# A change to a kernel

A Trainium2 kernel in raw Bass. Each change is traced through the code before it is run; then its result is given, and at the end why.

## The inputs

From the reference program:

~~~python
kernel_name = 'mk_adaln_ffn_d1_seqx_r4_8b305b'
~~~

The reference program's inputs, by name, type and shape:

~~~text
x: float32 [128, 64, 1024]
cond_128: float32 [128, 128]
L0_cond_W0: float32 [128, 128]
L0_cond_b0: float32 [128]
L0_cond_W1: float32 [128, 128]
L0_cond_b1: float32 [128]
L0_cond_W2: float32 [128, 8]
L0_cond_b2: float32 [8]
L0_cond_weight: float32 [8, 64, 64, 1]
L0_cond_bias_k: float32 [8, 64]
L0_ffn_base_W: float32 [1024, 1024]
L0_ffn_router_W: float32 [8, 1024]
L0_ffn_lora_A: float32 [8, 1024, 16]
L0_ffn_lora_B: float32 [8, 16, 1024]
~~~

## The kernel

This version passes the check below.

~~~python
import concourse.bass as bass
from concourse import mybir
from contextlib import ExitStack
def adaln_ffn_kernel(nc, x, cond, w0, b0, w1, b1, w2, b2, weight, bias_k, base_w, router_w, lora_a, lora_b, out):
    f32, f32r = mybir.dt.float32, mybir.dt.float32r
    ALU, ACT, AX = mybir.AluOpType, mybir.ActivationFunctionType, mybir.AxisListType
    B, C, D = x.shape
    P = 128
    PAR = P // C
    NT = B // PAR
    NC = D // P
    K = weight.shape[0]
    E, _, R = lora_a.shape
    ER = E * R
    NW = D + ER + E
    LW = ER + E
    SCALING = 32 / 16
    BANK = 512
    HALF = NC // 2
    XR = 4
    WS = 4
    TOP = 2
    OG = BANK // NT
    x_t = x.rearrange("(t b) c d -> t (b c) d", b=PAR)
    out_t = out.rearrange("(t b) c d -> t (b c) d", b=PAR)
    bias_dram = nc.dram_tensor("bias_rows", [NT, PAR * C], f32)
    ctx = ExitStack()
    with ctx:
        def sb(name, shape, dt=f32):
            return ctx.enter_context(nc.sbuf_tensor(name, shape, dt))
        def sem(name):
            return ctx.enter_context(nc.semaphore(name))
        w_hi = sb("w_hi", [P, NC, NW], f32r)
        w_lo = sb("w_lo", [P, NC, NW], f32r)
        lb_hi = sb("lb_hi", [ER, D], f32r)
        lb_lo = sb("lb_lo", [ER, D], f32r)
        agg = sb("agg", [P, NT, C])
        x_sb = sb("x_sb", [P, XR, D])
        bias_sb = sb("bias_sb", [P, XR, P])
        x_hi = sb("x_hi", [P, 2, D], f32r)
        x_lo = sb("x_lo", [P, 2, D], f32r)
        a_raw = sb("a_raw", [P, XR, P])
        a_hi = sb("a_hi", [P, 2, P], f32r)
        a_lo = sb("a_lo", [P, 2, P], f32r)
        y_sum = sb("y_sum", [P, 2, BANK])
        y_hi = sb("y_hi", [P, 2, D], f32r)
        y_lo = sb("y_lo", [P, 2, D], f32r)
        out_sb = sb("out_sb", [P, 2, D])
        logits = sb("logits", [P, E])
        neg_max = sb("neg_max", [P, 1])
        beats = sb("beats", [P, E, 2 * E])
        ties = sb("ties", [P, E, E])
        earlier = sb("earlier", [P, E, E])
        rank = sb("rank", [P, E])
        chosen = sb("chosen", [P, E])
        exps = sb("exps", [P, E])
        picked = sb("picked", [P, E])
        total = sb("total", [P, 1])
        inv_total = sb("inv_total", [P, 1])
        gate = sb("gate", [P, E])
        mid = sb("mid", [P, ER])
        mid_hi = sb("mid_hi", [ER, P], f32r)
        mid_lo = sb("mid_lo", [ER, P], f32r)
        w_stage = sb("w_stage", [P, WS, D])
        la_raw = sb("la_raw", [P, NC, E, R])
        lb_raw = out_sb[:, 0, :]
        rw_raw = out_sb[0:E, 1, :]
        mixk = sb("mixk", [K, C, C])
        ident = sb("ident", [P, P])
        cond_sb = sb("cond_sb", [P, P])
        cond_t = sb("cond_t", [P, P])
        w0_sb, w1_sb = sb("w0_sb", [P, P]), sb("w1_sb", [P, P])
        w2_sb = sb("w2_sb", [P, K])
        b0_sb, b1_sb = sb("b0_sb", [P, 1]), sb("b1_sb", [P, 1])
        b2_sb = sb("b2_sb", [P, K])
        h1, h2 = sb("h1", [P, P]), sb("h2", [P, P])
        att = sb("att", [P, K])
        att_nm = sb("att_nm", [P, 1])
        att_sum = sb("att_sum", [P, 1])
        att_t = sb("att_t", [K, B])
        bk_sb = sb("bk_sb", [K, C])
        bias_rows = sb("bias_rows_sb", [B, C])
        acc = [[ctx.enter_context(nc.psum_tensor(f"acc{s}{h}", [P, BANK], f32)) for h in range(2)] for s in range(2)]
        side = [ctx.enter_context(nc.psum_tensor(f"side{s}", [P, BANK], f32)) for s in range(2)]
        y_ps = [ctx.enter_context(nc.psum_tensor(f"y_ps{h}", [P, BANK], f32)) for h in range(2)]
        MT = 256
        cond_in, mlp_in, mix_in, rw_in, la_in, lb_in = (sem(n) for n in (
            "cond_in", "mlp_in", "mix_in", "rw_in", "la_in", "lb_in"))
        w_in = [sem(f"w_in{s}") for s in range(WS)]
        zeros_set, consts_set = sem("zeros_set"), sem("consts_set")
        cond_on_pe, cond_t_ready = sem("cond_on_pe"), sem("cond_t_ready")
        mlp_mm, mlp_act, att_step, att_exp = sem("mlp_mm"), sem("mlp_act"), sem("att_step"), sem("att_exp")
        att_tr, att_t_ready, bias_mm, bias_ready, bias_out = (sem(n) for n in (
            "att_tr", "att_t_ready", "bias_mm", "bias_ready", "bias_out"))
        w_tr, w_hi_set, w_lo_set = sem("w_tr"), sem("w_hi_set"), sem("w_lo_set")
        rw_tr, rw_hi_set, rw_lo_set = sem("rw_tr"), sem("rw_hi_set"), sem("rw_lo_set")
        la_hi_set, la_lo_set, lb_hi_set, lb_lo_set = (sem(n) for n in (
            "la_hi_set", "la_lo_set", "lb_hi_set", "lb_lo_set"))
        agg_mm, agg_even, agg_odd = sem("agg_mm"), sem("agg_even"), sem("agg_odd")
        x_in = [sem(f"x_in{s}") for s in range(XR)]
        mix_w_in = [sem(f"mix_w_in{s}") for s in range(XR)]
        MIX_W = 16 * (PAR + 1)
        x_hi_ready, x_lo_ready, a_hi_ready, a_lo_ready = (sem(n) for n in (
            "x_hi_ready", "x_lo_ready", "a_hi_ready", "a_lo_ready"))
        mixed, y_sum_ready, y_hi_ready, y_lo_ready = (sem(n) for n in (
            "mixed", "y_sum_ready", "y_hi_ready", "y_lo_ready"))
        main_done, route_step, exps_ready, mid_tr, mid_hi_ready, mid_lo_ready = (sem(n) for n in (
            "main_done", "route_step", "exps_ready", "mid_tr", "mid_hi_ready", "mid_lo_ready"))
        up_done, out_ready = sem("up_done"), sem("out_ready")
        out_stored = [sem(f"out_stored{s}") for s in range(2)]
        ROUTE = 12
        def from_tile(t, n):
            return t >= n if isinstance(t, int) else True
        def before_tile(t, n):
            return t < n if isinstance(t, int) else True
        def over_tiles(eng, body):
            for t in range(XR):
                body(t, t)
            with eng.Fori(1, NT // XR - 1) as i:
                for k in range(XR):
                    body(i * XR + k, k)
            for t in range(NT - XR, NT):
                body(t, t % XR)
        block = ctx.enter_context(nc.Block())
        @block.sync
        def _(sp):
            sp.dma_start(cond_sb[:, :], cond).then_inc(cond_in, 16)
            sp.dma_start(w0_sb[:, :], w0).then_inc(mlp_in, 16)
            sp.dma_start(w1_sb[:, :], w1).then_inc(mlp_in, 16)
            sp.dma_start(w2_sb[:, :], w2).then_inc(mlp_in, 16)
            sp.dma_start(b0_sb[:, :], b0.rearrange("(p a) -> p a", a=1)).then_inc(mlp_in, 16)
            sp.dma_start(b1_sb[:, :], b1.rearrange("(p a) -> p a", a=1)).then_inc(mlp_in, 16)
            sp.dma_start(b2_sb[:, :], b2.partition_broadcast(P)).then_inc(mlp_in, 16)
            sp.dma_start(mixk[:, :, :], weight.rearrange("k o i a -> k o (i a)")).then_inc(mix_in, 16)
            sp.dma_start(bk_sb[:, :], bias_k).then_inc(mix_in, 16)
            for g in range(D // P):
                if g >= WS:
                    sp.wait_ge(w_tr, 2 * (g - WS + 1))
                sp.dma_start(w_stage[:, g % WS, :], base_w[g * P:(g + 1) * P, :]).then_inc(w_in[g % WS], 16)
            def mixing_weights(t, k):
                for b in range(PAR):
                    part = slice(b * C, (b + 1) * C)
                    sp.dma_start(a_raw[part, k, part], agg[part, t, :]).then_inc(mix_w_in[k], 16)
                sp.dma_start(bias_sb[:, k, :], bias_dram[t, :].partition_broadcast(P)).then_inc(mix_w_in[k], 16)
            def load(t, k):
                sp.wait_ge(out_ready, 2 * (t - XR) + 2)
                sp.dma_start(x_sb[:, k, :], x_t[t, :, :]).then_inc(x_in[k], 16)
                mixing_weights(t, k)
            for k in range(XR):
                sp.dma_start(x_sb[:, k, :], x_t[k, :, :]).then_inc(x_in[k], 16)
            sp.wait_ge(bias_ready, 1)
            sp.dma_start(bias_dram.rearrange("t (b c) -> (t b) c", b=PAR), bias_rows[:, :]).then_inc(bias_out, 16)
            sp.wait_ge(bias_out, 16)
            sp.wait_ge(agg_even, C // OG)
            sp.wait_ge(agg_odd, C // OG)
            sp.wait_ge(zeros_set, 3)
            for k in range(XR):
                mixing_weights(k, k)
            with sp.Fori(1, NT // XR) as i:
                for k in range(XR):
                    load(i * XR + k, k)
        @block.gpsimd
        def _(pool):
            nc.gpsimd.memset(ident[:, :], 0.0).then_inc(zeros_set, 1)
            nc.gpsimd.memset(earlier[:, :, :], 1.0).then_inc(zeros_set, 1)
            nc.gpsimd.memset(a_raw[:, :, :], 0.0).then_inc(zeros_set, 1)
            pool.wait_ge(zeros_set, 3)
            nc.gpsimd.affine_select(out=ident[:, :], in_=ident[:, :], compare_op=ALU.not_equal, fill=1.0,
                                    base=0, pattern=[[-1, P]], channel_multiplier=1).then_inc(consts_set, 1)
            nc.gpsimd.affine_select(out=earlier[:, :, :], in_=earlier[:, :, :], compare_op=ALU.is_gt, fill=0.0,
                                    base=0, pattern=[[1, E], [-1, E]], channel_multiplier=0).then_inc(consts_set, 1)
            pool.wait_ge(la_in, 16 * NC)
            la_v = la_raw[:, :, :, :].rearrange("p c e r -> p c (e r)")
            nc.gpsimd.tensor_copy(w_hi[:, :, D:D + ER], la_v).then_inc(la_hi_set, 1)
            pool.wait_ge(la_hi_set, 1)
            nc.gpsimd.tensor_tensor(w_lo[:, :, D:D + ER], la_v, w_hi[:, :, D:D + ER].bitcast(f32),
                                    ALU.subtract).then_inc(la_lo_set, 1)
            pool.wait_ge(lb_in, 16)
            nc.gpsimd.tensor_copy(lb_hi[:, :], lb_raw[:, :]).then_inc(lb_hi_set, 1)
            pool.wait_ge(lb_hi_set, 1)
            nc.gpsimd.tensor_tensor(lb_lo[:, :], lb_raw[:, :], lb_hi[:, :].bitcast(f32),
                                    ALU.subtract).then_inc(lb_lo_set, 1)
        @block.tensor
        def _(pe):
            def transpose_w(g):
                pe.wait_ge(w_in[g % WS], 16 * (g // WS + 1))
                for h in range(2):
                    if g >= 2:
                        pe.wait_ge(w_lo_set, 2 * (g - 2) + h + 1)
                    for j in range(HALF):
                        c = h * HALF + j
                        last = nc.tensor.transpose(acc[g % 2][h][:, j * P:(j + 1) * P],
                                                   w_stage[:, g % WS, c * P:(c + 1) * P], ident[:, :])
                    last.then_inc(w_tr, 1)
            att_tb = att_t[:, :].rearrange("k (t b) -> k t b", b=PAR)
            def mixing_kernels(n):
                if n >= 2:
                    pe.wait_ge(agg_even, n - 1)
                    pe.wait_ge(agg_odd, n - 1)
                for j in range(OG):
                    for b in range(PAR):
                        last = nc.tensor.matmul(y_ps[n % 2][b * C:(b + 1) * C, j * NT:(j + 1) * NT],
                                                mixk[:, OG * n + j, :], att_tb[:, :, b], start=True, stop=True)
                last.then_inc(agg_mm, 1)
            pe.wait_ge(consts_set, 2)
            pe.wait_ge(cond_in, 16)
            nc.tensor.transpose(side[0][:, 0:P], cond_sb[:, :], ident[:, :]).then_inc(cond_on_pe, 1)
            transpose_w(0)
            pe.wait_ge(cond_t_ready, 1)
            pe.wait_ge(mlp_in, 16 * 6)
            nc.tensor.matmul(side[1][:, 0:P], w0_sb[:, :], cond_t[:, :], start=True, stop=True).then_inc(mlp_mm, 1)
            transpose_w(1)
            pe.wait_ge(mlp_act, 1)
            nc.tensor.matmul(side[0][:, 0:P], w1_sb[:, :], h1[:, :], start=True, stop=True).then_inc(mlp_mm, 1)
            transpose_w(2)
            pe.wait_ge(mlp_act, 2)
            nc.tensor.matmul(side[1][:, 0:K], h2[:, :], w2_sb[:, :], start=True, stop=True).then_inc(mlp_mm, 1)
            transpose_w(3)
            pe.wait_ge(att_step, 4)
            nc.tensor.transpose(side[0][0:K, 0:B], att[:, :], ident[:, :]).then_inc(att_tr, 1)
            pe.wait_ge(rw_in, 16)
            for c in range(NC):
                last = nc.tensor.transpose(side[1][:, c * E:(c + 1) * E], rw_raw[:, c * P:(c + 1) * P],
                                           ident[0:E, 0:E])
            last.then_inc(rw_tr, 1)
            pe.wait_ge(mix_in, 32)
            pe.wait_ge(att_t_ready, 1)
            nc.tensor.matmul(side[0][:, 0:C], att_t[:, :], bk_sb[:, :], start=True, stop=True).then_inc(bias_mm, 1)
            for n in range(C // OG):
                mixing_kernels(n)
                if n % 2 == 1:
                    transpose_w(4 + n // 2)
            def mix_chunk(t, k, c):
                s, h, j = k % 2, c // HALF, c % HALF
                if c == 0:
                    pe.wait_ge(x_hi_ready, t + 1)
                    pe.wait_ge(x_lo_ready, t + 1)
                    pe.wait_ge(a_hi_ready, t + 1)
                    pe.wait_ge(a_lo_ready, t + 1)
                if j == 0:
                    if isinstance(t, int) and t == 0:
                        pe.wait_ge(agg_even, C // OG)
                        pe.wait_ge(agg_odd, C // OG)
                    else:
                        pe.wait_ge(y_sum_ready, 2 * (t - 1) + h + 1)
                cols = slice(c * P, (c + 1) * P)
                o = y_ps[h][:, j * P:(j + 1) * P]
                nc.tensor.matmul(o, x_hi[:, s, cols], a_hi[:, s, :], start=True, stop=False)
                nc.tensor.matmul(o, x_hi[:, s, cols], a_lo[:, s, :], start=False, stop=False)
                last = nc.tensor.matmul(o, x_lo[:, s, cols], a_hi[:, s, :], start=False, stop=True)
                if j == HALF - 1:
                    last.then_inc(mixed, 1)
            def main_chunk(t, k, c):
                s = k % 2
                if c % HALF == 0:
                    pe.wait_ge(y_hi_ready, 2 * t + c // HALF + 1)
                    pe.wait_ge(y_lo_ready, 2 * t + c // HALF + 1)
                if c == 0 and from_tile(t, 2):
                    pe.wait_ge(out_ready, 2 * (t - 2) + 2)
                cols = slice(c * P, (c + 1) * P)
                groups = ((acc[s][0][:, :], slice(0, BANK), False), (acc[s][1][:, :], slice(BANK, 2 * BANK), False),
                          (side[s][:, 0:LW], slice(D, NW), True))
                for y, w, first, final in ((y_hi, w_hi, True, False), (y_hi, w_lo, False, False),
                                           (y_lo, w_hi, False, True)):
                    for o, wc, closes in groups:
                        last = nc.tensor.matmul(o, y[:, s, cols], w[:, c, wc], start=(c == 0 and first),
                                                stop=(closes and c == NC - 1 and final))
                if c == NC - 1:
                    last.then_inc(main_done, 1)
            def transpose_mid(t, k):
                pe.wait_ge(route_step, ROUTE * t + ROUTE)
                nc.tensor.transpose(side[k % 2][:, MT:MT + P], mid[:, :], ident[:, :]).then_inc(mid_tr, 1)
            def up(t, k):
                s = k % 2
                pe.wait_ge(mid_hi_ready, t + 1)
                pe.wait_ge(mid_lo_ready, t + 1)
                for m, w, final in ((mid_hi, lb_hi, False), (mid_hi, lb_lo, False), (mid_lo, lb_hi, True)):
                    for h in range(2):
                        last = nc.tensor.matmul(acc[s][h][:, :], m[:, :], w[:, h * BANK:(h + 1) * BANK],
                                                start=False, stop=final)
                last.then_inc(up_done, 1)
            for c in range(NC):
                mix_chunk(0, 0, c)
            pe.wait_ge(w_hi_set, 2 * NC)
            pe.wait_ge(w_lo_set, 2 * NC)
            pe.wait_ge(rw_hi_set, 1)
            pe.wait_ge(rw_lo_set, 1)
            pe.wait_ge(la_lo_set, 1)
            pe.wait_ge(lb_lo_set, 1)
            def tile(t, k):
                for c in range(NC):
                    main_chunk(t, k, c)
                    if before_tile(t, NT - 1):
                        mix_chunk(t + 1, (k + 1) % XR, c)
                    if c == 2 and from_tile(t, 1):
                        transpose_mid(t - 1, (k - 1) % XR)
                    if c == 4 and from_tile(t, 1):
                        up(t - 1, (k - 1) % XR)
            over_tiles(pe, tile)
            transpose_mid(NT - 1, (NT - 1) % XR)
            up(NT - 1, (NT - 1) % XR)
        @block.scalar
        def _(act):
            act.dma_start(rw_raw[:, :], router_w).then_inc(rw_in, 16)
            for c in range(NC):
                act.dma_start(la_raw[:, c, :, :],
                              lora_a[:, c * P:(c + 1) * P, :].rearrange("e p r -> p e r")).then_inc(la_in, 16)
            act.dma_start(lb_raw[:, :], lora_b.rearrange("e r d -> (e r) d")).then_inc(lb_in, 16)
            def take_w(g):
                for h in range(2):
                    act.wait_ge(w_tr, 2 * g + h + 1)
                    nc.scalar.activation(w_hi[:, h * HALF:(h + 1) * HALF, g * P:(g + 1) * P],
                                         acc[g % 2][h][:, :].rearrange("p (c n) -> p c n", c=HALF),
                                         ACT.Copy).then_inc(w_hi_set, 1)
            take_w(0)
            act.wait_ge(mlp_mm, 1)
            nc.scalar.activation(h1[:, :], side[1][:, 0:P], ACT.Gelu, bias=b0_sb[:, :]).then_inc(mlp_act, 1)
            take_w(1)
            act.wait_ge(mlp_mm, 2)
            nc.scalar.activation(h2[:, :], side[0][:, 0:P], ACT.Gelu, bias=b1_sb[:, :]).then_inc(mlp_act, 1)
            take_w(2)
            act.wait_ge(att_step, 2)
            nc.scalar.activation(exps[:, :], att[:, :], ACT.Exp, bias=att_nm[:, :],
                                 accum_out=att_sum[:, :]).then_inc(att_exp, 1)
            take_w(3)
            for n in range(C // OG):
                act.wait_ge(agg_mm, n + 1)
                nc.scalar.activation(agg[0:C, :, OG * n:OG * n + OG],
                                     y_ps[n % 2][0:C, :].rearrange("p (o t) -> p t o", o=OG),
                                     ACT.Copy).then_inc(agg_even, 1)
                if n % 2 == 1:
                    take_w(4 + n // 2)
            act.wait_ge(rw_tr, 1)
            nc.scalar.activation(w_hi[:, :, D + ER:NW], side[1][:, 0:NC * E].rearrange("p (c e) -> p c e", c=NC),
                                 ACT.Copy).then_inc(rw_hi_set, 1)
            def split_x(t, k):
                act.wait_ge(x_in[k], (t - k) * (16 // XR) + 16)
                if from_tile(t, 2):
                    act.wait_ge(mixed, 2 * (t - 2) + 2)
                nc.scalar.activation(x_hi[:, k % 2, :], x_sb[:, k, :], ACT.Copy).then_inc(x_hi_ready, 1)
                act.wait_ge(mix_w_in[k], (t - k) * (MIX_W // XR) + MIX_W)
                nc.scalar.activation(a_hi[:, k % 2, :], a_raw[:, k, :], ACT.Copy).then_inc(a_hi_ready, 1)
            def split_y(t, k, h):
                act.wait_ge(y_sum_ready, 2 * t + h + 1)
                if from_tile(t, 2):
                    act.wait_ge(main_done, t - 1)
                nc.scalar.activation(y_hi[:, k % 2, h * BANK:(h + 1) * BANK], y_sum[:, h, :],
                                     ACT.Copy).then_inc(y_hi_ready, 1)
            def exponents(t, k):
                act.wait_ge(route_step, ROUTE * t + 2)
                nc.scalar.activation(exps[:, :], logits[:, :], ACT.Exp, bias=neg_max[:, :]).then_inc(exps_ready, 1)
            def split_mid(t, k):
                act.wait_ge(mid_tr, t + 1)
                if from_tile(t, 1):
                    act.wait_ge(up_done, t)
                nc.scalar.activation(mid_hi[:, :], side[k % 2][:, MT:MT + P], ACT.Copy).then_inc(mid_hi_ready, 1)
            split_x(0, 0)
            split_x(1, 1)
            split_y(0, 0, 0)
            def tile(t, k):
                if from_tile(t, 1):
                    exponents(t - 1, (k - 1) % XR)
                split_y(t, k, 1)
                if before_tile(t, NT - 2):
                    split_x(t + 2, (k + 2) % XR)
                if from_tile(t, 1):
                    split_mid(t - 1, (k - 1) % XR)
                if before_tile(t, NT - 1):
                    split_y(t + 1, (k + 1) % XR, 0)
                if from_tile(t, 1):
                    store(t - 1, (k - 1) % XR)
            def store(t, k):
                act.wait_ge(out_ready, 2 * t + 2)
                act.dma_start(out_t[t, :, :], out_sb[:, k % 2, :]).then_inc(out_stored[k % 2], 16)
            over_tiles(act, tile)
            exponents(NT - 1, (NT - 1) % XR)
            split_mid(NT - 1, (NT - 1) % XR)
            store(NT - 1, (NT - 1) % XR)
            for s in range(2):
                act.wait_ge(out_stored[s], 16 * (NT // 2))
        @block.vector
        def _(dve):
            def take_w(g):
                for h in range(2):
                    dve.wait_ge(w_hi_set, 2 * g + h + 1)
                    w = (slice(None), slice(h * HALF, (h + 1) * HALF), slice(g * P, (g + 1) * P))
                    nc.vector.tensor_tensor(w_lo[w], acc[g % 2][h][:, :].rearrange("p (c n) -> p c n", c=HALF),
                                            w_hi[w].bitcast(f32), ALU.subtract).then_inc(w_lo_set, 1)
            dve.wait_ge(cond_on_pe, 1)
            nc.vector.tensor_copy(cond_t[:, :], side[0][:, 0:P]).then_inc(cond_t_ready, 1)
            take_w(0)
            take_w(1)
            take_w(2)
            dve.wait_ge(mlp_mm, 3)
            nc.vector.tensor_tensor(att[:, :], side[1][:, 0:K], b2_sb[:, :], ALU.add).then_inc(att_step, 1)
            dve.wait_ge(att_step, 1)
            nc.vector.tensor_reduce(att_nm[:, :], att[:, :], AX.X, ALU.max, negate=True).then_inc(att_step, 1)
            dve.wait_ge(att_exp, 1)
            nc.vector.reciprocal(att_sum[:, :], att_sum[:, :]).then_inc(att_step, 1)
            dve.wait_ge(att_step, 3)
            nc.vector.tensor_scalar(att[:, :], exps[:, :], att_sum[:, :], None, ALU.mult).then_inc(att_step, 1)
            dve.wait_ge(att_tr, 1)
            nc.vector.tensor_copy(att_t[:, :], side[0][0:K, 0:B]).then_inc(att_t_ready, 1)
            take_w(3)
            dve.wait_ge(bias_mm, 1)
            nc.vector.tensor_copy(bias_rows[:, :], side[0][:, 0:C]).then_inc(bias_ready, 1)
            for n in range(C // OG):
                dve.wait_ge(agg_mm, n + 1)
                nc.vector.tensor_copy(agg[C:P, :, OG * n:OG * n + OG],
                                      y_ps[n % 2][C:P, :].rearrange("p (o t) -> p t o", o=OG)).then_inc(agg_odd, 1)
                if n % 2 == 1:
                    take_w(4 + n // 2)
            dve.wait_ge(rw_hi_set, 1)
            rw = (slice(None), slice(None), slice(D + ER, NW))
            nc.vector.tensor_tensor(w_lo[rw], side[1][:, 0:NC * E].rearrange("p (c e) -> p c e", c=NC),
                                    w_hi[rw].bitcast(f32), ALU.subtract).then_inc(rw_lo_set, 1)
            def split_x(t, k):
                dve.wait_ge(x_hi_ready, t + 1)
                nc.vector.tensor_tensor(x_lo[:, k % 2, :], x_sb[:, k, :], x_hi[:, k % 2, :].bitcast(f32),
                                        ALU.subtract).then_inc(x_lo_ready, 1)
                dve.wait_ge(a_hi_ready, t + 1)
                nc.vector.tensor_tensor(a_lo[:, k % 2, :], a_raw[:, k, :], a_hi[:, k % 2, :].bitcast(f32),
                                        ALU.subtract).then_inc(a_lo_ready, 1)
            def add_bias(t, k, h):
                dve.wait_ge(mixed, 2 * t + h + 1)
                nc.vector.tensor_tensor(y_sum[:, h, :].rearrange("p (c r) -> p c r", c=HALF),
                                        y_ps[h][:, :].rearrange("p (c r) -> p c r", c=HALF),
                                        bias_sb[:, k, :].unsqueeze(1).broadcast_to([P, HALF, P]),
                                        ALU.add).then_inc(y_sum_ready, 1)
            def split_y(t, k, h):
                dve.wait_ge(y_hi_ready, 2 * t + h + 1)
                cols = slice(h * BANK, (h + 1) * BANK)
                nc.vector.tensor_tensor(y_lo[:, k % 2, cols], y_sum[:, h, :], y_hi[:, k % 2, cols].bitcast(f32),
                                        ALU.subtract).then_inc(y_lo_ready, 1)
            def route_logits(t, k):
                dve.wait_ge(main_done, t + 1)
                nc.vector.tensor_copy(logits[:, :], side[k % 2][:, ER:LW]).then_inc(route_step, 1)
                dve.wait_ge(route_step, ROUTE * t + 1)
                nc.vector.tensor_reduce(neg_max[:, :], logits[:, :], AX.X, ALU.max, negate=True).then_inc(route_step, 1)
            def route_choice(t, k):
                other = logits[:, :].unsqueeze(1).broadcast_to([P, E, E])
                own = logits[:, :].unsqueeze(2).broadcast_to([P, E, E])
                nc.vector.tensor_tensor(beats[:, :, 0:E], other, own, ALU.is_gt).then_inc(route_step, 1)
                nc.vector.tensor_tensor(ties[:, :, :], other, own, ALU.is_equal).then_inc(route_step, 1)
                dve.wait_ge(route_step, ROUTE * t + 4)
                nc.vector.tensor_tensor(beats[:, :, E:2 * E], ties[:, :, :], earlier[:, :, :],
                                        ALU.mult).then_inc(route_step, 1)
                dve.wait_ge(route_step, ROUTE * t + 5)
                nc.vector.tensor_reduce(rank[:, :], beats[:, :, :], AX.X, ALU.add).then_inc(route_step, 1)
                dve.wait_ge(route_step, ROUTE * t + 6)
                nc.vector.tensor_scalar(chosen[:, :], rank[:, :], float(TOP), None, ALU.is_lt).then_inc(route_step, 1)
            def route_weigh(t, k):
                dve.wait_ge(route_step, ROUTE * t + 7)
                dve.wait_ge(exps_ready, t + 1)
                nc.vector.tensor_tensor(picked[:, :], exps[:, :], chosen[:, :], ALU.mult).then_inc(route_step, 1)
                dve.wait_ge(route_step, ROUTE * t + 8)
                nc.vector.tensor_reduce(total[:, :], picked[:, :], AX.X, ALU.add).then_inc(route_step, 1)
                dve.wait_ge(route_step, ROUTE * t + 9)
                nc.vector.reciprocal(inv_total[:, :], total[:, :]).then_inc(route_step, 1)
                dve.wait_ge(route_step, ROUTE * t + 10)
                nc.vector.tensor_scalar(gate[:, :], picked[:, :], inv_total[:, :], SCALING,
                                        ALU.mult, ALU.mult).then_inc(route_step, 1)
                dve.wait_ge(route_step, ROUTE * t + 11)
                if from_tile(t, 1):
                    dve.wait_ge(mid_tr, t)
                nc.vector.tensor_tensor(mid[:, :].rearrange("p (e r) -> p e r", e=E),
                                        side[k % 2][:, 0:ER].rearrange("p (e r) -> p e r", e=E),
                                        gate[:, :].unsqueeze(2).broadcast_to([P, E, R]),
                                        ALU.mult).then_inc(route_step, 1)
            def split_mid(t, k):
                dve.wait_ge(mid_hi_ready, t + 1)
                nc.vector.tensor_tensor(mid_lo[:, :], side[k % 2][:, MT:MT + P], mid_hi[:, :].bitcast(f32),
                                        ALU.subtract).then_inc(mid_lo_ready, 1)
            def add_x(t, k):
                dve.wait_ge(up_done, t + 1)
                if from_tile(t, 2):
                    dve.wait_ge(out_stored[k % 2], 8 * (t - k % 2))
                for h in range(2):
                    cols = slice(h * BANK, (h + 1) * BANK)
                    nc.vector.tensor_tensor(out_sb[:, k % 2, cols], acc[k % 2][h][:, :], x_sb[:, k, cols],
                                            ALU.add).then_inc(out_ready, 1)
            split_x(0, 0)
            split_x(1, 1)
            add_bias(0, 0, 0)
            split_y(0, 0, 0)
            def tile(t, k):
                if from_tile(t, 1):
                    route_logits(t - 1, (k - 1) % XR)
                add_bias(t, k, 1)
                if from_tile(t, 1):
                    route_choice(t - 1, (k - 1) % XR)
                    route_weigh(t - 1, (k - 1) % XR)
                split_y(t, k, 1)
                if before_tile(t, NT - 2):
                    split_x(t + 2, (k + 2) % XR)
                if from_tile(t, 1):
                    split_mid(t - 1, (k - 1) % XR)
                if before_tile(t, NT - 1):
                    add_bias(t + 1, (k + 1) % XR, 0)
                    split_y(t + 1, (k + 1) % XR, 0)
                if from_tile(t, 1):
                    add_x(t - 1, (k - 1) % XR)
            over_tiles(dve, tile)
            last = (NT - 1, (NT - 1) % XR)
            route_logits(*last)
            route_choice(*last)
            route_weigh(*last)
            split_mid(*last)
            add_x(*last)
    return nc
_INS = ['x', 'cond_128', 'L0_cond_W0', 'L0_cond_b0', 'L0_cond_W1', 'L0_cond_b1', 'L0_cond_W2', 'L0_cond_b2',
        'L0_cond_weight', 'L0_cond_bias_k', 'L0_ffn_base_W', 'L0_ffn_router_W', 'L0_ffn_lora_A', 'L0_ffn_lora_B']
def kernel(**inputs):
    import numpy as np
    import concourse.bacc as bacc
    from concourse.bass_utils import run_bass_kernel_spmd
    nc = bacc.Bacc("TRN2", target_bir_lowering=False, num_devices=1)
    arrays, args = {}, []
    for name in _INS:
        a = np.ascontiguousarray(inputs[name])
        arrays[f"in_{name}"] = a
        args.append(nc.dram_tensor(f"in_{name}", a.shape, mybir.dt.from_np(a.dtype), kind="ExternalInput").ap())
    shape = inputs['x'].shape
    args.append(nc.dram_tensor("out", shape, mybir.dt.float32, kind="ExternalOutput").ap())
    adaln_ffn_kernel(nc, *args)
    r = run_bass_kernel_spmd(nc, [arrays], core_ids=[0])
    return r.results[0]["out"]
~~~

## The check

Each version is built for the chip and then run in the instruction-level simulator with its race detector on. The run must end, and the outputs must be finite and agree with the reference within bounds. A version can fail by a data race, a semaphore race, a deadlock, NaN or inf, wrong values, a read of memory that it has not written, or a refusal by the build. The simulator fills memory that was never written with NaN and refuses most reads of bytes that still belong to an earlier tile.

## Change 1, to the kernel above

~~~diff
--- before.py
+++ after.py
@@ -13,14 +13,16 @@
     E, _, R = lora_a.shape
     ER = E * R
     NW = D + ER + E
-    LW = ER + E
+    GW = -(-NW // 3 // 4) * 4
+    GROUPS = [(0, GW), (GW, 2 * GW), (2 * GW, NW)]
+    SIDE = D - 2 * GW
     SCALING = 32 / 16
     BANK = 512
     HALF = NC // 2
     XR = 4
-    WS = 4
     TOP = 2
-    OG = BANK // NT
+    OG = BANK // B
+    NA = C // PAR // OG
     x_t = x.rearrange("(t b) c d -> t (b c) d", b=PAR)
     out_t = out.rearrange("(t b) c d -> t (b c) d", b=PAR)
     bias_dram = nc.dram_tensor("bias_rows", [NT, PAR * C], f32)
@@ -37,11 +39,7 @@
         agg = sb("agg", [P, NT, C])
         x_sb = sb("x_sb", [P, XR, D])
         bias_sb = sb("bias_sb", [P, XR, P])
-        x_hi = sb("x_hi", [P, 2, D], f32r)
-        x_lo = sb("x_lo", [P, 2, D], f32r)
-        a_raw = sb("a_raw", [P, XR, P])
-        a_hi = sb("a_hi", [P, 2, P], f32r)
-        a_lo = sb("a_lo", [P, 2, P], f32r)
+        mix_w = sb("mix_w", [P, XR, P])
         y_sum = sb("y_sum", [P, 2, BANK])
         y_hi = sb("y_hi", [P, 2, D], f32r)
         y_lo = sb("y_lo", [P, 2, D], f32r)
@@ -61,8 +59,8 @@
         mid = sb("mid", [P, ER])
         mid_hi = sb("mid_hi", [ER, P], f32r)
         mid_lo = sb("mid_lo", [ER, P], f32r)
-        w_stage = sb("w_stage", [P, WS, D])
-        la_raw = sb("la_raw", [P, NC, E, R])
+        w_stage = sb("w_stage", [P, D // P, D])
+        lmix_w = sb("lmix_w", [P, NC, E, R])
         lb_raw = out_sb[:, 0, :]
         rw_raw = out_sb[0:E, 1, :]
         mixk = sb("mixk", [K, C, C])
@@ -80,13 +78,14 @@
         att_t = sb("att_t", [K, B])
         bk_sb = sb("bk_sb", [K, C])
         bias_rows = sb("bias_rows_sb", [B, C])
-        acc = [[ctx.enter_context(nc.psum_tensor(f"acc{s}{h}", [P, BANK], f32)) for h in range(2)] for s in range(2)]
-        side = [ctx.enter_context(nc.psum_tensor(f"side{s}", [P, BANK], f32)) for s in range(2)]
+        acc = [[ctx.enter_context(nc.psum_tensor(f"acc{s}{h}", [P, BANK], f32)) for h in range(3)] for s in range(2)]
         y_ps = [ctx.enter_context(nc.psum_tensor(f"y_ps{h}", [P, BANK], f32)) for h in range(2)]
-        MT = 256
+        side = [acc[s][2] for s in range(2)]
+        MID = slice(SIDE, SIDE + ER)
+        mid_ps = y_ps[1][:, 0:P]
         cond_in, mlp_in, mix_in, rw_in, la_in, lb_in = (sem(n) for n in (
             "cond_in", "mlp_in", "mix_in", "rw_in", "la_in", "lb_in"))
-        w_in = [sem(f"w_in{s}") for s in range(WS)]
+        w_in = [sem(f"w_in{s}") for s in range(D // P)]
         zeros_set, consts_set = sem("zeros_set"), sem("consts_set")
         cond_on_pe, cond_t_ready = sem("cond_on_pe"), sem("cond_t_ready")
         mlp_mm, mlp_act, att_step, att_exp = sem("mlp_mm"), sem("mlp_act"), sem("att_step"), sem("att_exp")
@@ -96,12 +95,10 @@
         rw_tr, rw_hi_set, rw_lo_set = sem("rw_tr"), sem("rw_hi_set"), sem("rw_lo_set")
         la_hi_set, la_lo_set, lb_hi_set, lb_lo_set = (sem(n) for n in (
             "la_hi_set", "la_lo_set", "lb_hi_set", "lb_lo_set"))
-        agg_mm, agg_even, agg_odd = sem("agg_mm"), sem("agg_even"), sem("agg_odd")
+        agg_mm, agg_act, agg_dve = sem("agg_mm"), sem("agg_act"), sem("agg_dve")
         x_in = [sem(f"x_in{s}") for s in range(XR)]
         mix_w_in = [sem(f"mix_w_in{s}") for s in range(XR)]
         MIX_W = 16 * (PAR + 1)
-        x_hi_ready, x_lo_ready, a_hi_ready, a_lo_ready = (sem(n) for n in (
-            "x_hi_ready", "x_lo_ready", "a_hi_ready", "a_lo_ready"))
         mixed, y_sum_ready, y_hi_ready, y_lo_ready = (sem(n) for n in (
             "mixed", "y_sum_ready", "y_hi_ready", "y_lo_ready"))
         main_done, route_step, exps_ready, mid_tr, mid_hi_ready, mid_lo_ready = (sem(n) for n in (
@@ -121,6 +118,12 @@
                     body(i * XR + k, k)
             for t in range(NT - XR, NT):
                 body(t, t % XR)
+        def take_agg(eng, copy, taken, n, b):
+            eng.wait_ge(agg_mm, n + 1)
+            for o in range(PAR):
+                src = y_ps[n % 2][o * C:(o + 1) * C, :].rearrange("i (j t b) -> i b t j", j=OG, b=PAR)[:, b, :, :]
+                dst = agg[b * C:(b + 1) * C, :, :].rearrange("i t (n j o) -> i n o t j", j=OG, o=PAR)[:, n, o, :, :]
+                copy(dst, src).then_inc(taken, 1)
         block = ctx.enter_context(nc.Block())
         @block.sync
         def _(sp):
@@ -134,16 +137,14 @@
             sp.dma_start(mixk[:, :, :], weight.rearrange("k o i a -> k o (i a)")).then_inc(mix_in, 16)
             sp.dma_start(bk_sb[:, :], bias_k).then_inc(mix_in, 16)
             for g in range(D // P):
-                if g >= WS:
-                    sp.wait_ge(w_tr, 2 * (g - WS + 1))
-                sp.dma_start(w_stage[:, g % WS, :], base_w[g * P:(g + 1) * P, :]).then_inc(w_in[g % WS], 16)
+                sp.dma_start(w_stage[:, g, :], base_w[g * P:(g + 1) * P, :]).then_inc(w_in[g], 16)
             def mixing_weights(t, k):
                 for b in range(PAR):
                     part = slice(b * C, (b + 1) * C)
-                    sp.dma_start(a_raw[part, k, part], agg[part, t, :]).then_inc(mix_w_in[k], 16)
+                    sp.dma_start(mix_w[part, k, part], agg[part, t, :]).then_inc(mix_w_in[k], 16)
                 sp.dma_start(bias_sb[:, k, :], bias_dram[t, :].partition_broadcast(P)).then_inc(mix_w_in[k], 16)
             def load(t, k):
-                sp.wait_ge(out_ready, 2 * (t - XR) + 2)
+                sp.wait_ge(out_ready, 3 * (t - XR) + 3)
                 sp.dma_start(x_sb[:, k, :], x_t[t, :, :]).then_inc(x_in[k], 16)
                 mixing_weights(t, k)
             for k in range(XR):
@@ -151,8 +152,8 @@
             sp.wait_ge(bias_ready, 1)
             sp.dma_start(bias_dram.rearrange("t (b c) -> (t b) c", b=PAR), bias_rows[:, :]).then_inc(bias_out, 16)
             sp.wait_ge(bias_out, 16)
-            sp.wait_ge(agg_even, C // OG)
-            sp.wait_ge(agg_odd, C // OG)
+            sp.wait_ge(agg_act, PAR * NA)
+            sp.wait_ge(agg_dve, PAR * NA)
             sp.wait_ge(zeros_set, 3)
             for k in range(XR):
                 mixing_weights(k, k)
@@ -163,14 +164,14 @@
         def _(pool):
             nc.gpsimd.memset(ident[:, :], 0.0).then_inc(zeros_set, 1)
             nc.gpsimd.memset(earlier[:, :, :], 1.0).then_inc(zeros_set, 1)
-            nc.gpsimd.memset(a_raw[:, :, :], 0.0).then_inc(zeros_set, 1)
+            nc.gpsimd.memset(mix_w[:, :, :], 0.0).then_inc(zeros_set, 1)
             pool.wait_ge(zeros_set, 3)
             nc.gpsimd.affine_select(out=ident[:, :], in_=ident[:, :], compare_op=ALU.not_equal, fill=1.0,
                                     base=0, pattern=[[-1, P]], channel_multiplier=1).then_inc(consts_set, 1)
             nc.gpsimd.affine_select(out=earlier[:, :, :], in_=earlier[:, :, :], compare_op=ALU.is_gt, fill=0.0,
                                     base=0, pattern=[[1, E], [-1, E]], channel_multiplier=0).then_inc(consts_set, 1)
             pool.wait_ge(la_in, 16 * NC)
-            la_v = la_raw[:, :, :, :].rearrange("p c e r -> p c (e r)")
+            la_v = lmix_w[:, :, :, :].rearrange("p c e r -> p c (e r)")
             nc.gpsimd.tensor_copy(w_hi[:, :, D:D + ER], la_v).then_inc(la_hi_set, 1)
             pool.wait_ge(la_hi_set, 1)
             nc.gpsimd.tensor_tensor(w_lo[:, :, D:D + ER], la_v, w_hi[:, :, D:D + ER].bitcast(f32),
@@ -183,24 +184,24 @@
         @block.tensor
         def _(pe):
             def transpose_w(g):
-                pe.wait_ge(w_in[g % WS], 16 * (g // WS + 1))
+                pe.wait_ge(w_in[g], 16)
                 for h in range(2):
                     if g >= 2:
                         pe.wait_ge(w_lo_set, 2 * (g - 2) + h + 1)
                     for j in range(HALF):
                         c = h * HALF + j
                         last = nc.tensor.transpose(acc[g % 2][h][:, j * P:(j + 1) * P],
-                                                   w_stage[:, g % WS, c * P:(c + 1) * P], ident[:, :])
+                                                   w_stage[:, g, c * P:(c + 1) * P], ident[:, :])
                     last.then_inc(w_tr, 1)
-            att_tb = att_t[:, :].rearrange("k (t b) -> k t b", b=PAR)
             def mixing_kernels(n):
                 if n >= 2:
-                    pe.wait_ge(agg_even, n - 1)
-                    pe.wait_ge(agg_odd, n - 1)
+                    pe.wait_ge(agg_act, 2 * (n - 1))
+                    pe.wait_ge(agg_dve, 2 * (n - 1))
                 for j in range(OG):
-                    for b in range(PAR):
-                        last = nc.tensor.matmul(y_ps[n % 2][b * C:(b + 1) * C, j * NT:(j + 1) * NT],
-                                                mixk[:, OG * n + j, :], att_tb[:, :, b], start=True, stop=True)
+                    o = (OG * n + j) * PAR
+                    last = nc.tensor.matmul(y_ps[n % 2][:, j * B:(j + 1) * B],
+                                            mixk[:, o:o + PAR, :].rearrange("k o i -> k (o i)"), att_t[:, :],
+                                            start=True, stop=True)
                 last.then_inc(agg_mm, 1)
             pe.wait_ge(consts_set, 2)
             pe.wait_ge(cond_in, 16)
@@ -226,28 +227,26 @@
             pe.wait_ge(mix_in, 32)
             pe.wait_ge(att_t_ready, 1)
             nc.tensor.matmul(side[0][:, 0:C], att_t[:, :], bk_sb[:, :], start=True, stop=True).then_inc(bias_mm, 1)
-            for n in range(C // OG):
+            for n in range(NA):
                 mixing_kernels(n)
                 if n % 2 == 1:
                     transpose_w(4 + n // 2)
             def mix_chunk(t, k, c):
-                s, h, j = k % 2, c // HALF, c % HALF
+                h, j = c // HALF, c % HALF
                 if c == 0:
-                    pe.wait_ge(x_hi_ready, t + 1)
-                    pe.wait_ge(x_lo_ready, t + 1)
-                    pe.wait_ge(a_hi_ready, t + 1)
-                    pe.wait_ge(a_lo_ready, t + 1)
+                    pe.wait_ge(x_in[k], (t - k) * (16 // XR) + 16)
+                    pe.wait_ge(mix_w_in[k], (t - k) * (MIX_W // XR) + MIX_W)
                 if j == 0:
                     if isinstance(t, int) and t == 0:
-                        pe.wait_ge(agg_even, C // OG)
-                        pe.wait_ge(agg_odd, C // OG)
+                        pe.wait_ge(agg_act, PAR * NA)
+                        pe.wait_ge(agg_dve, PAR * NA)
                     else:
                         pe.wait_ge(y_sum_ready, 2 * (t - 1) + h + 1)
-                cols = slice(c * P, (c + 1) * P)
-                o = y_ps[h][:, j * P:(j + 1) * P]
-                nc.tensor.matmul(o, x_hi[:, s, cols], a_hi[:, s, :], start=True, stop=False)
-                nc.tensor.matmul(o, x_hi[:, s, cols], a_lo[:, s, :], start=False, stop=False)
-                last = nc.tensor.matmul(o, x_lo[:, s, cols], a_hi[:, s, :], start=False, stop=True)
+                    if h == 1 and from_tile(t, 2):
+                        pe.wait_ge(mid_hi_ready, t - 1)
+                        pe.wait_ge(mid_lo_ready, t - 1)
+                last = nc.tensor.matmul(y_ps[h][:, j * P:(j + 1) * P], x_sb[:, k, c * P:(c + 1) * P], mix_w[:, k, :],
+                                        start=True, stop=True)
                 if j == HALF - 1:
                     last.then_inc(mixed, 1)
             def main_chunk(t, k, c):
@@ -256,28 +255,28 @@
                     pe.wait_ge(y_hi_ready, 2 * t + c // HALF + 1)
                     pe.wait_ge(y_lo_ready, 2 * t + c // HALF + 1)
                 if c == 0 and from_tile(t, 2):
-                    pe.wait_ge(out_ready, 2 * (t - 2) + 2)
+                    pe.wait_ge(out_ready, 3 * (t - 2) + 3)
                 cols = slice(c * P, (c + 1) * P)
-                groups = ((acc[s][0][:, :], slice(0, BANK), False), (acc[s][1][:, :], slice(BANK, 2 * BANK), False),
-                          (side[s][:, 0:LW], slice(D, NW), True))
                 for y, w, first, final in ((y_hi, w_hi, True, False), (y_hi, w_lo, False, False),
                                            (y_lo, w_hi, False, True)):
-                    for o, wc, closes in groups:
-                        last = nc.tensor.matmul(o, y[:, s, cols], w[:, c, wc], start=(c == 0 and first),
-                                                stop=(closes and c == NC - 1 and final))
+                    for g, (a, z) in enumerate(GROUPS):
+                        last = nc.tensor.matmul(acc[s][g][:, 0:z - a], y[:, s, cols], w[:, c, a:z],
+                                                start=(c == 0 and first), stop=(c == NC - 1 and final))
                 if c == NC - 1:
                     last.then_inc(main_done, 1)
             def transpose_mid(t, k):
                 pe.wait_ge(route_step, ROUTE * t + ROUTE)
-                nc.tensor.transpose(side[k % 2][:, MT:MT + P], mid[:, :], ident[:, :]).then_inc(mid_tr, 1)
+                pe.wait_ge(y_sum_ready, 2 * min(t + 1, NT - 1) + 2 if isinstance(t, int) else 2 * t + 4)
+                nc.tensor.transpose(mid_ps, mid[:, :], ident[:, :]).then_inc(mid_tr, 1)
             def up(t, k):
                 s = k % 2
                 pe.wait_ge(mid_hi_ready, t + 1)
                 pe.wait_ge(mid_lo_ready, t + 1)
                 for m, w, final in ((mid_hi, lb_hi, False), (mid_hi, lb_lo, False), (mid_lo, lb_hi, True)):
-                    for h in range(2):
-                        last = nc.tensor.matmul(acc[s][h][:, :], m[:, :], w[:, h * BANK:(h + 1) * BANK],
-                                                start=False, stop=final)
+                    for g, (a, z) in enumerate(GROUPS):
+                        z = min(z, D)
+                        last = nc.tensor.matmul(acc[s][g][:, 0:z - a], m[:, :], w[:, a:z], start=False, stop=final,
+                                                skip_group_check=True)
                 last.then_inc(up_done, 1)
             for c in range(NC):
                 mix_chunk(0, 0, c)
@@ -303,7 +302,7 @@
         def _(act):
             act.dma_start(rw_raw[:, :], router_w).then_inc(rw_in, 16)
             for c in range(NC):
-                act.dma_start(la_raw[:, c, :, :],
+                act.dma_start(lmix_w[:, c, :, :],
                               lora_a[:, c * P:(c + 1) * P, :].rearrange("e p r -> p e r")).then_inc(la_in, 16)
             act.dma_start(lb_raw[:, :], lora_b.rearrange("e r d -> (e r) d")).then_inc(lb_in, 16)
             def take_w(g):
@@ -323,23 +322,13 @@
             nc.scalar.activation(exps[:, :], att[:, :], ACT.Exp, bias=att_nm[:, :],
                                  accum_out=att_sum[:, :]).then_inc(att_exp, 1)
             take_w(3)
-            for n in range(C // OG):
-                act.wait_ge(agg_mm, n + 1)
-                nc.scalar.activation(agg[0:C, :, OG * n:OG * n + OG],
-                                     y_ps[n % 2][0:C, :].rearrange("p (o t) -> p t o", o=OG),
-                                     ACT.Copy).then_inc(agg_even, 1)
+            for n in range(NA):
+                take_agg(act, nc.scalar.copy, agg_act, n, 0)
                 if n % 2 == 1:
                     take_w(4 + n // 2)
             act.wait_ge(rw_tr, 1)
             nc.scalar.activation(w_hi[:, :, D + ER:NW], side[1][:, 0:NC * E].rearrange("p (c e) -> p c e", c=NC),
                                  ACT.Copy).then_inc(rw_hi_set, 1)
-            def split_x(t, k):
-                act.wait_ge(x_in[k], (t - k) * (16 // XR) + 16)
-                if from_tile(t, 2):
-                    act.wait_ge(mixed, 2 * (t - 2) + 2)
-                nc.scalar.activation(x_hi[:, k % 2, :], x_sb[:, k, :], ACT.Copy).then_inc(x_hi_ready, 1)
-                act.wait_ge(mix_w_in[k], (t - k) * (MIX_W // XR) + MIX_W)
-                nc.scalar.activation(a_hi[:, k % 2, :], a_raw[:, k, :], ACT.Copy).then_inc(a_hi_ready, 1)
             def split_y(t, k, h):
                 act.wait_ge(y_sum_ready, 2 * t + h + 1)
                 if from_tile(t, 2):
@@ -353,16 +342,12 @@
                 act.wait_ge(mid_tr, t + 1)
                 if from_tile(t, 1):
                     act.wait_ge(up_done, t)
-                nc.scalar.activation(mid_hi[:, :], side[k % 2][:, MT:MT + P], ACT.Copy).then_inc(mid_hi_ready, 1)
-            split_x(0, 0)
-            split_x(1, 1)
+                nc.scalar.activation(mid_hi[:, :], mid_ps, ACT.Copy).then_inc(mid_hi_ready, 1)
             split_y(0, 0, 0)
             def tile(t, k):
                 if from_tile(t, 1):
                     exponents(t - 1, (k - 1) % XR)
                 split_y(t, k, 1)
-                if before_tile(t, NT - 2):
-                    split_x(t + 2, (k + 2) % XR)
                 if from_tile(t, 1):
                     split_mid(t - 1, (k - 1) % XR)
                 if before_tile(t, NT - 1):
@@ -370,7 +355,7 @@
                 if from_tile(t, 1):
                     store(t - 1, (k - 1) % XR)
             def store(t, k):
-                act.wait_ge(out_ready, 2 * t + 2)
+                act.wait_ge(out_ready, 3 * t + 3)
                 act.dma_start(out_t[t, :, :], out_sb[:, k % 2, :]).then_inc(out_stored[k % 2], 16)
             over_tiles(act, tile)
             exponents(NT - 1, (NT - 1) % XR)
@@ -404,24 +389,17 @@
             take_w(3)
             dve.wait_ge(bias_mm, 1)
             nc.vector.tensor_copy(bias_rows[:, :], side[0][:, 0:C]).then_inc(bias_ready, 1)
-            for n in range(C // OG):
-                dve.wait_ge(agg_mm, n + 1)
-                nc.vector.tensor_copy(agg[C:P, :, OG * n:OG * n + OG],
-                                      y_ps[n % 2][C:P, :].rearrange("p (o t) -> p t o", o=OG)).then_inc(agg_odd, 1)
+            for n in range(NA):
+                take_agg(dve, nc.vector.tensor_copy, agg_dve, n, 1)
                 if n % 2 == 1:
                     take_w(4 + n // 2)
             dve.wait_ge(rw_hi_set, 1)
             rw = (slice(None), slice(None), slice(D + ER, NW))
             nc.vector.tensor_tensor(w_lo[rw], side[1][:, 0:NC * E].rearrange("p (c e) -> p c e", c=NC),
                                     w_hi[rw].bitcast(f32), ALU.subtract).then_inc(rw_lo_set, 1)
-            def split_x(t, k):
-                dve.wait_ge(x_hi_ready, t + 1)
-                nc.vector.tensor_tensor(x_lo[:, k % 2, :], x_sb[:, k, :], x_hi[:, k % 2, :].bitcast(f32),
-                                        ALU.subtract).then_inc(x_lo_ready, 1)
-                dve.wait_ge(a_hi_ready, t + 1)
-                nc.vector.tensor_tensor(a_lo[:, k % 2, :], a_raw[:, k, :], a_hi[:, k % 2, :].bitcast(f32),
-                                        ALU.subtract).then_inc(a_lo_ready, 1)
             def add_bias(t, k, h):
+                if h == 0:
+                    dve.wait_ge(mix_w_in[k], (t - k) * (MIX_W // XR) + MIX_W)
                 dve.wait_ge(mixed, 2 * t + h + 1)
                 nc.vector.tensor_tensor(y_sum[:, h, :].rearrange("p (c r) -> p c r", c=HALF),
                                         y_ps[h][:, :].rearrange("p (c r) -> p c r", c=HALF),
@@ -434,7 +412,7 @@
                                         ALU.subtract).then_inc(y_lo_ready, 1)
             def route_logits(t, k):
                 dve.wait_ge(main_done, t + 1)
-                nc.vector.tensor_copy(logits[:, :], side[k % 2][:, ER:LW]).then_inc(route_step, 1)
+                nc.vector.tensor_copy(logits[:, :], side[k % 2][:, SIDE + ER:SIDE + ER + E]).then_inc(route_step, 1)
                 dve.wait_ge(route_step, ROUTE * t + 1)
                 nc.vector.tensor_reduce(neg_max[:, :], logits[:, :], AX.X, ALU.max, negate=True).then_inc(route_step, 1)
             def route_choice(t, k):
@@ -464,23 +442,21 @@
                 if from_tile(t, 1):
                     dve.wait_ge(mid_tr, t)
                 nc.vector.tensor_tensor(mid[:, :].rearrange("p (e r) -> p e r", e=E),
-                                        side[k % 2][:, 0:ER].rearrange("p (e r) -> p e r", e=E),
+                                        side[k % 2][:, MID].rearrange("p (e r) -> p e r", e=E),
                                         gate[:, :].unsqueeze(2).broadcast_to([P, E, R]),
                                         ALU.mult).then_inc(route_step, 1)
             def split_mid(t, k):
                 dve.wait_ge(mid_hi_ready, t + 1)
-                nc.vector.tensor_tensor(mid_lo[:, :], side[k % 2][:, MT:MT + P], mid_hi[:, :].bitcast(f32),
+                nc.vector.tensor_tensor(mid_lo[:, :], mid_ps, mid_hi[:, :].bitcast(f32),
                                         ALU.subtract).then_inc(mid_lo_ready, 1)
             def add_x(t, k):
                 dve.wait_ge(up_done, t + 1)
                 if from_tile(t, 2):
                     dve.wait_ge(out_stored[k % 2], 8 * (t - k % 2))
-                for h in range(2):
-                    cols = slice(h * BANK, (h + 1) * BANK)
-                    nc.vector.tensor_tensor(out_sb[:, k % 2, cols], acc[k % 2][h][:, :], x_sb[:, k, cols],
+                for g, (a, z) in enumerate(GROUPS):
+                    z = min(z, D)
+                    nc.vector.tensor_tensor(out_sb[:, k % 2, a:z], acc[k % 2][g][:, 0:z - a], x_sb[:, k, a:z],
                                             ALU.add).then_inc(out_ready, 1)
-            split_x(0, 0)
-            split_x(1, 1)
             add_bias(0, 0, 0)
             split_y(0, 0, 0)
             def tile(t, k):
@@ -491,8 +467,6 @@
                     route_choice(t - 1, (k - 1) % XR)
                     route_weigh(t - 1, (k - 1) % XR)
                 split_y(t, k, 1)
-                if before_tile(t, NT - 2):
-                    split_x(t + 2, (k + 2) % XR)
                 if from_tile(t, 1):
                     split_mid(t - 1, (k - 1) % XR)
                 if before_tile(t, NT - 1):
~~~

### Trace

1. Hunks in order.
- Constants: `GW`, `GROUPS`, `SIDE` replace `LW`; `OG = BANK // B`; `NA` is new; `WS` goes.
- SBUF: `x_hi`, `x_lo`, `a_hi`, `a_lo` go; `a_raw` becomes `mix_w`, `la_raw` becomes `lmix_w`; `w_stage` has 8 slots.
- PSUM: `acc` is 2x3 banks, `side` aliases `acc[s][2]`, `mid_ps` aliases `y_ps[1][:, 0:P]`.
- Semaphores: 8 of `w_in`; `agg_act`/`agg_dve`; four x/a ready semaphores go.
- `take_agg`: new evacuation of `y_ps` by ACT and DVE.
- sync: no `w_tr` wait, `out_ready` counted in threes, new agg counts.
- gpsimd: renames.
- tensor: `mixing_kernels` writes 128 partitions per matmul; `mix_chunk` is a single fp32 matmul; `main_chunk`, `up` and `transpose_mid` use the new layout.
- scalar and vector: `split_x` goes, evacuation by `take_agg`, new slices, `add_x` in three parts.

2. Shapes. `part` blocks and `agg[C:P]` with `PAR` of 2 fit C = 64. `cond_sb` [P, P] and `att_t` [K, B] give B = 128, so NT = 64. `rw_raw`, `w_hi` and the two 512 halves give D = 1024, NC = 8, HALF = 4. `mid_hi` [ER, P] is copied from 128 partitions, so ER = 128. With E = 8, NW = 1160, GW = 388 and the groups are 388, 388, 384 wide. SIDE = 248; lora columns are 248:376 and logits 376:384, inside a 512-word bank. E = 4 also gives GW = 388. PSUM: 6 + 2 = 8 banks. SBUF: `w_stage` adds 16 KiB per partition and the four removed buffers give back 18 KiB, so space closes.

3. Weight staging. Each `w_stage[:, g, :]` is written once and `w_in[g]` reaches 16 once; `transpose_w` waits 16. The dropped `w_tr` wait guarded only slot reuse, which no longer exists. Closed.

4. Index map of the aggregation. OG = 4, NA = 64 // 2 // 4 = 8. For n = 0, j = 0: `o` = 0, the stationary is `mixk[:, 0:2, :]` as [K, 128], and the output at partition o*64+i, column j*128 + (t b). In `take_agg`, `src` selects b and leaves (i, t, j); `dst` views the 64 columns as (n 8, j 4, o 2), selects n and o and also leaves (i, t, j). Channel (n*4+j)*2+o matches `o = (OG * n + j) * PAR`. At n = 7, j = 3 the channels are 62 and 63. Values and bounds close. Input and output start at partition 0 or 64, and one operand is PSUM; no second input stands there.

5. Counts. Each call adds 2 per n. PE at n = 2 waits for 2, so n = 0 was read; at n = 7 it waits for 12, so n = 5 was read. Final waits are `PAR * NA` = 16. Buffer reuse in `y_ps` is ordered.

6. Do ACT and DVE meet in one bank in this evacuation? ACT runs `take_agg(act, nc.scalar.copy, agg_act, n, 0)` and DVE runs `take_agg(dve, nc.vector.tensor_copy, agg_dve, n, 1)`. Both contain `eng.wait_ge(agg_mm, n + 1)` and then loop `for o in range(PAR)` over `y_ps[n % 2][o * C:(o + 1) * C, :]`.
For n = 0, both are released by the same matmul. ACT reads bank `y_ps[0]`, partitions 0 to 63, columns of b = 0; DVE reads the same bank, partitions 0 to 63, columns of b = 1. Then both read partitions 64 to 127. Nothing makes DVE wait for `agg_act`, or ACT for `agg_dve`.
Before the change ACT read `y_ps[n % 2][0:C, :]` and DVE `y_ps[n % 2][C:P, :]`, which are different 32-partition quadrants. The column interleave does not separate the two now: the Trainium skill (PSUM) states that two engines on one bank and quadrant collide, ScalarE read against VectorE read included, even at disjoint columns. The destinations are apart (`agg` 0:64 and 64:128), so only the PSUM side is at issue. An earlier-work skew might separate the first pair, but n = 0..7 repeat the pattern with both engines released by one increment. This is a bank conflict that no wait orders.

7. Elsewhere, do ACT and DVE share a bank? In `take_w`, DVE waits `w_hi_set` for the same half; in the router columns it waits `rw_hi_set`; in `split_mid` it waits `mid_hi_ready`. Those pairs are ordered.

8. Does `mid_ps` overwrite live mix output? In tile T, `transpose_mid(T-1)` stands at c = 2, when `y_ps[1]` holds the mix of T. It waits `y_sum_ready` for 2(T-1)+4 = 2T+2, which `add_bias(T, k, 1)` reaches. At T = 1 that is 4. After the loop `min` gives 128, which is reached. Next, `mix_chunk(T+1, k, 4)` waits `mid_hi_ready` and `mid_lo_ready` for T, the splits of T-1. With no mix in the last tile, `up(62)` waits both at 63 before `transpose_mid(63)`. Closed.

9. Can those waits cycle? DVE in tile T runs `add_bias(T,1)` before the route steps, whose input `main_done` T came from the preceding tile. ACT's `split_y(T,1)` needs only `y_sum_ready` 2T+2. Its `split_mid(T-1)` needs `mid_tr` T, issued at c = 2, before the c = 4 wait. DVE's `add_bias(T+1, 0)` needs mixes c = 0..3, also issued before it. No cycle.

10. Accumulation. `start` at c = 0 clears each bank's bits, and each group writes one column range per bank. `up` adds to columns 0:388, 0:388 and 0:248, where bits are set; the `stop` before it has no effect on the bits by the Trainium skill (PSUM). DVE's reads of `side` precede `up` through `route_step` and `mid_tr`. Restart at T = 2 waits `out_ready` 3, the third `add_x` part of tile 0. Closed.

11. Waits lost with `split_x`. PE now waits `x_in[k]` and `mix_w_in[k]`: tile 0 gives 16 and 48, tile 4 gives 32 and 96, tile 60 gives 256 and 768. DVE reads `x_sb` in `add_x` after `up_done`, behind `mixed` and PE's own wait; `bias_sb` has its own `mix_w_in` wait. `load(t)` waits `out_ready` 3(t-4)+3, after all readers of that slot. The off-diagonal zeros of `mix_w` come from the memset before `zeros_set` 3. Closed. `store` uses 3t+3, matching three increments.

12. Forecast: the main pipeline, counts and shapes hold. The one fault is step 6, met in the setup at n = 0 and repeated through n = 7: ACT and DVE read one PSUM bank and quadrant with no ordering. Whether the detector counts a pair of reads is the remaining doubt; the check names bank conflicts, so a data race is forecast.

Verdict before the run: it fails with a data race (chance of passing: 36 in 100).

### Result

The version failed with a data race.

~~~text
PsumBankConflict: PSUM bank conflict (core 0): Activation READ(y_ps0) and the earlier DVE READ(y_ps0) both use PSUM bank 6, partitions 0-31, and nothing orders them: the earlier instruction is DVE instruction #16 and engine Activation is only synchronized with DVE instructions through #12.
Prior Instruction I-2120 : DVE TensorCopy wait:S[agg_mm]>=1 out=[dt.float32@agg_set+262144:[[4096, 64], [64, 64], [2, 4]]] in=[dt.float32@y_ps0_set+1:[[512, 64], [2, 64], [128, 4]]]  update:S[agg_dve]++1
Current Instruction I-1800 : ACT TensorCopy wait:S[agg_mm]>=1 out=[dt.float32@agg_set:[[4096, 64], [64, 64], [2, 4]]] in=[dt.float32@y_ps0_set:[[512, 64], [2, 64], [128, 4]]]  update:S[agg_act]++1
~~~

## Trying a fix

Step 6 found it: at n = 0 DVE instruction #16 and the ACT copy, both released by `agg_mm` 1, read `y_ps0`, bank 6, partitions 0-31. The in offset `+1` is DVE's b = 1. Splitting by o instead gives each engine its own quadrants without waits.

~~~diff
--- before.py
+++ after.py
@@ -119,7 +119,7 @@
             for t in range(NT - XR, NT):
                 body(t, t % XR)
-        def take_agg(eng, copy, taken, n, b):
+        def take_agg(eng, copy, taken, n, o):
             eng.wait_ge(agg_mm, n + 1)
-            for o in range(PAR):
+            for b in range(PAR):
                 src = y_ps[n % 2][o * C:(o + 1) * C, :].rearrange("i (j t b) -> i b t j", j=OG, b=PAR)[:, b, :, :]
                 dst = agg[b * C:(b + 1) * C, :, :].rearrange("i t (n j o) -> i n o t j", j=OG, o=PAR)[:, n, o, :, :]
~~~

ACT now reads only partitions 0-63 of each `y_ps` bank and DVE only 64-127, so no quadrant is shared. Each engine still adds two per n, so every count holds, and the four (o, b) copies remain. Both engines now write alternate words of the same `agg` partitions; a detector that rounds strides to ranges would object. A later fault in the main pipeline could also have been hidden, but steps 7 to 11 hold on recounting. Chance of passing: 80 in 100.

The patched version passed the check.

The run confirms that the detector accepts the split by quadrant and the interleaved `agg` writes; nothing was run on a chip. The patch cures the fault, adds no wait, and gives up neither overlap nor any part of the change. No other `take_agg` line needs mending. The forecast's "steps 7 to 11 hold on recounting" is too wide: two statements in step 9 are false, though its finding of no cycle stands.

## Why change 1 failed

The deciding rule is in the message and in the Trainium skill (PSUM): two engines may not use one bank and 32-partition quadrant unordered, reads against reads and disjoint columns included.

Before the change, ACT read `[0:C]` and DVE `[C:P]` of the bank, so their quadrants differed without any wait.

The fault is real on a chip where the two reads overlap in time: the skill measured ScalarE read with VectorE read raising `PSUM_COLLISION`, with mostly wrong data for the colliding readers. This kernel on a chip: not run.

The trace in hindsight. The forecast was right, and step 6 decided it, with the right cause, first pair and rule.

Step 9 is false in "ACT's `split_y(T,1)` needs only `y_sum_ready` 2T+2": from tile 2 the code also has `act.wait_ge(main_done, t - 1)`. That count is reached when the main chunks of tile T-2 end, so the finding of no cycle still holds. Step 9 is also wrong that `add_bias(T,1)` runs before the route steps: `route_logits(t - 1, (k - 1) % XR)`, which holds the first two of the twelve, stands before it in DVE's `tile`. Its only wait on another engine is `main_done` T, which PE reaches in the preceding tile, so this makes no cycle either.

The result settles step 12's doubt whether the detector counts a pair of reads: it does. Step 12 is false in "the check names bank conflicts": the check as printed lists a data race and does not name bank conflicts, and the run reports this conflict as a data race. The patched version keeps the three-group layout, the `mid_ps` alias and the waits, and its pass fits the findings of steps 8 to 11 in the simulator. Step 2's ER = 128 and its E = 8 both follow from the printed shape of `L0_ffn_lora_A`, [8, 1024, 16]; the message's strides confirm NT = 64 and C = 64.

To carry over. When a PSUM evacuation shared by ScalarE and VectorE is re-split, list the bank and 32-partition quadrants each engine reads per step: a split by interleaved columns leaves both in the same quadrants, and with no wait between them even two reads conflict.
